# Attention: byte-packed exponentials for the first half of the keys, with a paired-key value layout and unpacking on GpSimd

A Trainium2 kernel in raw Bass, reviewed for correctness before it was run.

## The reference

~~~python
import numpy as np
import jax
import jax.numpy as jnp
def _softmax(x, axis=-1):
    return jax.nn.softmax(x, axis=axis)
def _gelu(x):
    return jax.nn.gelu(x, approximate=True)
def _silu(x):
    return jax.nn.silu(x)
def _sigmoid(x):
    return jax.nn.sigmoid(x)
def _layernorm(x, axis=-1, eps=1e-05):
    m = jnp.mean(x, axis=axis, keepdims=True)
    v = jnp.var(x, axis=axis, keepdims=True)
    return (x - m) / jnp.sqrt(v + eps)
def _scatter_add(tgt, idx, src, axis=0):
    return tgt.at[idx].add(src)
def _segment_sum(src, seg, n):
    return jax.ops.segment_sum(src, seg, n)
kernel_name = 'mk_xattn_ffn_d1_seqx_r4_bdc1bd'
def setup_inputs(seed: int=0):
    np.random.seed(seed)
    _w = jnp.asarray
    def _rec_inputs():
        import jax
        import jax.numpy as jnp
        _rk = jax.random.key(seed)
        x = 7.22e-05 + 1 * jax.random.normal(jax.random.fold_in(_rk, 1), (4, 512, 512), jnp.float32)
        _lenS = 512 - jax.random.randint(jax.random.fold_in(_rk, 7), (4,), 0, max(1, 512 // 4) + 1, jnp.int32)
        _lenS2 = 1601 - jax.random.randint(jax.random.fold_in(_rk, 8), (4,), 0, max(1, 1601 // 4) + 1, jnp.int32)
        _ctx_2048P = jax.random.normal(jax.random.fold_in(_rk, 11), (4, 16, 512), jnp.float32)
        _ctx_2048c = jax.random.dirichlet(jax.random.fold_in(_rk, 511), 0.3 * jnp.ones((16,), jnp.float32), (4, 1601))
        _ctx_2048t = jnp.einsum('bsk,bkd->bsd', _ctx_2048c, _ctx_2048P)
        _ctx_2048t = _ctx_2048t * jax.lax.rsqrt(jnp.mean(jnp.square(_ctx_2048t)) + 1e-12) * 0.953939
        ctx_2048 = -0.000514642 + 1.00011 * (_ctx_2048t + 0.3 * jax.random.normal(jax.random.fold_in(_rk, 611), (4, 1601, 512), jnp.float32))
        return (x, ctx_2048)
    x, ctx_2048 = _rec_inputs()
    def _L0_xattn_setup():
        import jax, jax.numpy as jnp
        import numpy as np
        D_MODEL = 512
        NUM_HEADS = 16
        HEAD_DIM = D_MODEL // NUM_HEADS
        def _fq_sym(x, axis):
            s = jnp.max(jnp.abs(x), axis=axis, keepdims=True) / 127.0
            s = jnp.maximum(s, 1e-08)
            q = jnp.clip(jnp.round(x / s), -127.0, 127.0) * s
            return x + jax.lax.stop_gradient(q - x)
        def _fq_unsigned(x, axis):
            s = jnp.max(x, axis=axis, keepdims=True) / 255.0
            s = jnp.maximum(s, 1e-08)
            q = jnp.clip(jnp.round(x / s), 0.0, 255.0) * s
            return x + jax.lax.stop_gradient(q - x)
        key = jax.random.key(seed)
        ks = jax.random.split(key, 8)
        B, N, M, C = (2, 512, 128, D_MODEL)
        return {'x': jax.random.normal(ks[0], (B, N, C), jnp.float32), 'cond': jax.random.normal(ks[1], (B, M, C), jnp.float32), 'Wq': jax.random.normal(ks[2], (C, C), jnp.float32) * 0.02, 'bq': jnp.zeros((C,), jnp.float32), 'Wkv': jax.random.normal(ks[3], (C, 2 * C), jnp.float32) * 0.02, 'bkv': jnp.zeros((2 * C,), jnp.float32), 'Wp': jax.random.normal(ks[4], (C, C), jnp.float32) * 0.02, 'bp': jnp.zeros((C,), jnp.float32)}
    _L0_xattn_all = _L0_xattn_setup()
    _L0_xattn_in = {k: v for k, v in _L0_xattn_all.items() if k in ('Wq', 'bq', 'Wkv', 'bkv', 'Wp', 'bp')}
    del _L0_xattn_all
    def _L0_ffn_setup():
        import jax, jax.numpy as jnp
        import numpy as np
        BLOCK = 32
        BITS = 8
        def bf16_round(x):
            return x.astype(jnp.bfloat16).astype(jnp.float32)
        def mx_quant(x):
            s = x.shape
            xb = x.reshape(s[:-1] + (s[-1] // BLOCK, BLOCK))
            amax = jnp.max(jnp.abs(xb), axis=-1, keepdims=True)
            shared_exp = jnp.floor(jnp.log2(jnp.where(amax > 0, amax, 1.0)))
            scale = jnp.exp2(shared_exp - (BITS - 2))
            q = jnp.clip(jnp.round(xb / scale), -2.0 ** (BITS - 1), 2.0 ** (BITS - 1) - 1) * scale
            q = jnp.where(amax > 0, q, 0.0).reshape(s)
            return x + jax.lax.stop_gradient(q - x)
        def mx_linear(x, W, b):
            y = jnp.einsum('btk,ok->bto', mx_quant(x), mx_quant(W))
            return bf16_round(y + b)
        def mx_layernorm(x, w, b, eps=1e-05):
            mu = jnp.mean(x, axis=-1, keepdims=True)
            var = jnp.mean(jnp.square(x - mu), axis=-1, keepdims=True)
            return bf16_round((x - mu) * jax.lax.rsqrt(var + eps) * w + b)
        def mx_gelu(x):
            c = jnp.float32(0.7978845608028654)
            return bf16_round(0.5 * x * (1.0 + jnp.tanh(c * (x + 0.044715 * x * x * x))))
        key = jax.random.key(seed)
        ks = jax.random.split(key, 5)
        B, S, H = (2, 512, 512)
        inputs = jax.random.normal(ks[0], (B, S, H), dtype=jnp.float32)
        ln_w = jnp.ones((H,), dtype=jnp.float32)
        ln_b = jnp.zeros((H,), dtype=jnp.float32)
        W1 = jax.random.normal(ks[1], (4 * H, H), dtype=jnp.float32) * (1.0 / np.sqrt(H))
        b1 = jnp.zeros((4 * H,), dtype=jnp.float32)
        W2 = jax.random.normal(ks[2], (H, 4 * H), dtype=jnp.float32) * (1.0 / np.sqrt(4 * H))
        b2 = jnp.zeros((H,), dtype=jnp.float32)
        return {'inputs': inputs, 'ln_w': ln_w, 'ln_b': ln_b, 'W1': W1, 'b1': b1, 'W2': W2, 'b2': b2}
    _L0_ffn_all = _L0_ffn_setup()
    _L0_ffn_in = {k: v for k, v in _L0_ffn_all.items() if k in ('ln_w', 'ln_b', 'W1', 'b1', 'W2', 'b2')}
    del _L0_ffn_all
    return {'x': x, 'ctx_2048': ctx_2048, 'L0_xattn_Wq': _L0_xattn_in['Wq'], 'L0_xattn_bq': _L0_xattn_in['bq'], 'L0_xattn_Wkv': _L0_xattn_in['Wkv'], 'L0_xattn_bkv': _L0_xattn_in['bkv'], 'L0_xattn_Wp': _L0_xattn_in['Wp'], 'L0_xattn_bp': _L0_xattn_in['bp'], 'L0_ffn_ln_w': _L0_ffn_in['ln_w'], 'L0_ffn_ln_b': _L0_ffn_in['ln_b'], 'L0_ffn_W1': _L0_ffn_in['W1'], 'L0_ffn_b1': _L0_ffn_in['b1'], 'L0_ffn_W2': _L0_ffn_in['W2'], 'L0_ffn_b2': _L0_ffn_in['b2']}
def reference(x, ctx_2048, L0_xattn_Wq, L0_xattn_bq, L0_xattn_Wkv, L0_xattn_bkv, L0_xattn_Wp, L0_xattn_bp, L0_ffn_ln_w, L0_ffn_ln_b, L0_ffn_W1, L0_ffn_b1, L0_ffn_W2, L0_ffn_b2):
    import jax
    import jax.numpy as jnp
    def _L0_xattn_ref(x, cond, Wq, bq, Wkv, bkv, Wp, bp):
        import jax, jax.numpy as jnp
        import numpy as np
        D_MODEL = 512
        NUM_HEADS = 16
        HEAD_DIM = D_MODEL // NUM_HEADS
        def _fq_sym(x, axis):
            s = jnp.max(jnp.abs(x), axis=axis, keepdims=True) / 127.0
            s = jnp.maximum(s, 1e-08)
            q = jnp.clip(jnp.round(x / s), -127.0, 127.0) * s
            return x + jax.lax.stop_gradient(q - x)
        def _fq_unsigned(x, axis):
            s = jnp.max(x, axis=axis, keepdims=True) / 255.0
            s = jnp.maximum(s, 1e-08)
            q = jnp.clip(jnp.round(x / s), 0.0, 255.0) * s
            return x + jax.lax.stop_gradient(q - x)
        B, N, C = x.shape
        H, hd = (NUM_HEADS, HEAD_DIM)
        q = (x @ Wq + bq).reshape(1, B * N, H, hd)
        kv = (cond @ Wkv + bkv).reshape(1, -1, 2, H, hd)
        k, v = (kv[:, :, 0], kv[:, :, 1])
        scale = 1.0 / np.sqrt(hd).astype(np.float32)
        q = jnp.transpose(q * scale, (0, 2, 1, 3))
        k = jnp.transpose(k, (0, 2, 1, 3))
        v = jnp.transpose(v, (0, 2, 1, 3))
        q = _fq_sym(q, axis=-1)
        k = _fq_sym(k, axis=-1)
        v = _fq_sym(v, axis=2)
        attn = jnp.einsum('bhqd,bhkd->bhqk', q, k)
        attn = jax.nn.softmax(attn.astype(jnp.float32), axis=-1)
        attn = _fq_unsigned(attn, axis=-1)
        out = jnp.einsum('bhqk,bhkd->bhqd', attn, v)
        out = jnp.transpose(out, (0, 2, 1, 3)).reshape(B, N, C)
        return out @ Wp + bp
    def _L0_ffn_ref(inputs, ln_w, ln_b, W1, b1, W2, b2):
        import jax, jax.numpy as jnp
        import numpy as np
        BLOCK = 32
        BITS = 8
        def bf16_round(x):
            return x.astype(jnp.bfloat16).astype(jnp.float32)
        def mx_quant(x):
            s = x.shape
            xb = x.reshape(s[:-1] + (s[-1] // BLOCK, BLOCK))
            amax = jnp.max(jnp.abs(xb), axis=-1, keepdims=True)
            shared_exp = jnp.floor(jnp.log2(jnp.where(amax > 0, amax, 1.0)))
            scale = jnp.exp2(shared_exp - (BITS - 2))
            q = jnp.clip(jnp.round(xb / scale), -2.0 ** (BITS - 1), 2.0 ** (BITS - 1) - 1) * scale
            q = jnp.where(amax > 0, q, 0.0).reshape(s)
            return x + jax.lax.stop_gradient(q - x)
        def mx_linear(x, W, b):
            y = jnp.einsum('btk,ok->bto', mx_quant(x), mx_quant(W))
            return bf16_round(y + b)
        def mx_layernorm(x, w, b, eps=1e-05):
            mu = jnp.mean(x, axis=-1, keepdims=True)
            var = jnp.mean(jnp.square(x - mu), axis=-1, keepdims=True)
            return bf16_round((x - mu) * jax.lax.rsqrt(var + eps) * w + b)
        def mx_gelu(x):
            c = jnp.float32(0.7978845608028654)
            return bf16_round(0.5 * x * (1.0 + jnp.tanh(c * (x + 0.044715 * x * x * x))))
        x = bf16_round(inputs)
        residual = bf16_round(inputs)
        h = mx_layernorm(x, ln_w, ln_b)
        h = mx_linear(h, W1, b1)
        h = mx_gelu(h)
        h = mx_linear(h, W2, b2)
        return bf16_round(residual + h)
    x = x + _L0_xattn_ref(_layernorm(x, axis=-1), ctx_2048, L0_xattn_Wq, L0_xattn_bq, L0_xattn_Wkv, L0_xattn_bkv, L0_xattn_Wp, L0_xattn_bp)
    x = x + _L0_ffn_ref(_layernorm(x, axis=-1), L0_ffn_ln_w, L0_ffn_ln_b, L0_ffn_W1, L0_ffn_b1, L0_ffn_W2, L0_ffn_b2)
    return x
_drawn_inputs = setup_inputs
def setup_inputs(seed=0):
    import zlib
    import numpy as np
    out = dict(_drawn_inputs(seed))
    spreads = {'L0_xattn_bq': (0.0, 2.0),
     'L0_xattn_bkv': (0.0, 0.1),
     'L0_xattn_bp': (0.0, 0.1),
     'L0_ffn_ln_w': (1.0, 0.2),
     'L0_ffn_ln_b': (0.0, 0.1),
     'L0_ffn_b1': (0.0, 0.1),
     'L0_ffn_b2': (0.0, 0.1)}
    factors = {'L0_xattn_Wq': 7.623}
    for name, (base, spread) in spreads.items():
        noise = np.random.default_rng([zlib.crc32(name.encode()), seed]).standard_normal(out[name].shape)
        drawn = base * np.exp(spread * noise) if base else spread * noise
        out[name] = jnp.asarray(drawn.astype(out[name].dtype))
    for name, factor in factors.items():
        out[name] = (out[name] * factor).astype(out[name].dtype)
    return out
~~~

## The kernel before

This version passed the check below.

Parts that the change does not touch are left out, as marked.

~~~python
import math
from contextlib import ExitStack
import concourse.bass as bass
from concourse import mybir
F32 = mybir.dt.float32
BF16 = mybir.dt.bfloat16
FP16 = mybir.dt.float16
I32 = mybir.dt.int32
I16 = mybir.dt.int16
ALU = mybir.AluOpType
ACT = mybir.ActivationFunctionType
AX = mybir.AxisListType
ds = bass.ds
P = 128
BANK = 512
ROUND = 1.5 * 2.0 ** 23
EPS = 1e-5
TINY_SCALE = 1e-8
MX = 32
BIAS_ROWS = 96
MX_FLOOR = 2.0 ** -119
class Steps:
    def __init__(self, eng, sem, base=0):
        self.eng, self.sem, self.value = eng, sem, base
    def then_wait(self, ins):
        ins.then_inc(self.sem, 1)
        self.value = self.value + 1
        self.eng.wait_ge(self.sem, self.value)
def settle(eng, sem):
    eng.sem_inc(sem, 1)
class Phase:
# ... lines 32 to 38 left out
    def sb(self, name, shape, dt=F32):
        return self.stack.enter_context(self.nc.sbuf_tensor(f"{self.name}_{name}", shape, dt))
    def ps(self, name, shape, dt=F32):
        return self.stack.enter_context(self.nc.psum_tensor(f"{self.name}_{name}", shape, dt))
    def sem(self, name):
        return self.stack.enter_context(self.nc.semaphore(f"{self.name}_{name}"))
# ... lines 45 to 58 left out
def make_identities(nc, ident, identf):
    with Phase(nc, "ident") as ph:
        cleared, done = ph.sem("cleared"), ph.sem("done")
        block = ph.block()
        @block.gpsimd
        def _(pool):
            for m in (ident, identf):
                nc.gpsimd.memset(m[:], 0.0).then_inc(cleared, 1)
            pool.wait_ge(cleared, 2)
            for m in (ident, identf):
                nc.gpsimd.affine_select(out=m[:], in_=m[:], compare_op=ALU.not_equal, fill=1.0, base=0,
                                        pattern=[[-1, P]], channel_multiplier=1).then_inc(done, 1)
            pool.wait_ge(done, 2)
def project_queries(nc, A, identf, ident, x, wq, bq, wkv, bkv, scales, q_dram):
    T, C, H, HD = A.T, A.C, A.H, A.HD
    NT, CC = T // P, C // P
    with Phase(nc, "q") as ph:
# ... lines 76 to 86 left out
        ps_t = ph.ps("ps_t", [P, CC, P], BF16)
        qh = qf[:].rearrange("p (h d) -> p h d", d=HD)
        kv_loaded = ph.sem("wkv_loaded")
        var_ready, root_ready = ph.sem("var_ready"), ph.sem("root_ready")
# ... lines 91 to 94 left out
        qiT_copied, q_stored = ph.sem("qiT_copied"), ph.sem("q_stored")
        sp_passed = ph.sem("sp_passed")
        block = ph.block()
        @block.sync
        def _(sp):
            sp.dma_start(wkv[:], A.wkv.rearrange("(j p) n -> p j n", p=P)).then_inc(kv_loaded, 16)
            sp.dma_start(bkv[:], A.bkv.partition_broadcast(P)).then_inc(kv_loaded, 16)
            with sp.Fori(0, NT) as t:
                sp.wait_ge(qiT_copied, t + 1)
                settle(sp, sp_passed)
                sp.dma_start(q_dram.rearrange("(j p) t -> p j t", p=P)[:, :, ds(t * P, P)],
                             qiT[:, t % 2]).then_inc(q_stored, 16)
            sp.wait_ge(q_stored, 16 * NT)
            sp.wait_ge(kv_loaded, 32)
        @block.vector
        def _(dve):
# ... lines 111 to 124 left out
            def normalise(t):
                nc.vector.tensor_scalar(xn[:, t % 2, :], x[:, t, :], mean[:, ds(t, 1)], rstd[:, ds(t, 1)],
                                        ALU.subtract, ALU.mult).then_inc(xn_ready, 1)
            def quantise(t):
# ... lines 129 to 133 left out
                steps.then_wait(nc.vector.tensor_reduce(amax[:], qh, AX.X, ALU.max, apply_absolute_value=True))
                steps.then_wait(nc.vector.tensor_scalar(amax[:], amax[:], HD ** -0.5, 1.0 / 127.0,
                                                        ALU.mult, ALU.mult))
                nc.vector.tensor_scalar(scales[:, t, :, 1], amax[:], TINY_SCALE, -1.0, ALU.max, ALU.mult)
                nc.vector.tensor_scalar(scales[:, t, :, 0], amax[:], TINY_SCALE, None, ALU.max)
                steps.then_wait(nc.vector.tensor_scalar(inv[:], amax[:], TINY_SCALE, None, ALU.max))
                steps.then_wait(nc.vector.reciprocal(inv[:], inv[:]))
                steps.then_wait(nc.vector.tensor_scalar(inv[:], inv[:], HD ** -0.5, None, ALU.mult))
                steps.then_wait(nc.vector.tensor_tensor(qh, qh, over(inv[:], HD), ALU.mult))
                dve.wait_ge(qiT_ready, t)
                nc.vector.tensor_scalar(qi[:], qf[:], ROUND, ROUND, ALU.add, ALU.subtract).then_inc(qi_ready, 1)
# ... lines 145 to 225 left out
def quantise_ffn_weights(nc, A, ident, arena, x, wq, bq, w1_dram, w2_dram, bias_dram):
    C, F = A.C, A.F
    CC, FC = C // P, F // P
    N = FC * C
    B = N // MX
    with Phase(nc, "w") as ph:
# ... lines 232 to 240 left out
        GROUP = 8
# ... lines 242 to 284 left out
        def _(pe):
            for g, group in enumerate(groups):
# ... lines 287 to 289 left out
                for n, (m, src, _dst) in enumerate(group):
                    last = nc.tensor.transpose(ps_t[:, g % 4, n, :], wi[m][:, src:src + P], ident[:])
                last.then_inc(turned, 1)
        @block.scalar
        def _(act):
            for g, group in enumerate(groups):
                m, _src, dst = group[0]
                act.wait_ge(turned, g + 1)
                nc.scalar.activation(wT[m][:, dst:dst + GROUP * P].rearrange("p (n k) -> p n k", k=P),
                                     ps_t[:, g % 4], ACT.Copy).then_inc(copied, 1)
def project_keys_values(nc, A, identf, ident, wkv, bkv, v32, vmax, k_dram, v_dram):
    K, C, H, HD = A.K, A.C, A.H, A.HD
    CC = C // P
    NT = -(-K // P)
    FULL = K // P
    REST = K - FULL * P
    GROUP = 5
    GROUPS = FULL // GROUP
    assert NT == FULL + 1 and FULL % GROUP == 0 and GROUPS % 2 == 0
    with Phase(nc, "kv") as ph:
# ... lines 310 to 340 left out
        def _(sp):
# ... lines 342 to 344 left out
            def store(g, gu):
                sp.wait_ge(kT_copied, GROUP * g + GROUP)
                settle(sp, sp_passed)
                sp.dma_start(k_cols[:, :, ds(g * (GROUP * P), GROUP * P)], stage[:, gu]).then_inc(k_stored[gu], 16)
                sp.dma_start(v_rows[:, ds(g * GROUP, GROUP), :], v32[:, ds(g * GROUP, GROUP), :]).then_inc(v_stored, 16)
            k_cols = k_dram.rearrange("s (j p) n -> p (s j) n", p=P)
            v_rows = v_dram.rearrange("t p c -> p t c")
# ... lines 352 to 363 left out
            sp.wait_ge(cT_ready, GROUP * (GROUPS - 1))
            sp.dma_start(ctx[0:REST, GROUPS % 2, 0, :], A.ctx[FULL * P:K, :]).then_inc(c_loaded, 16)
            store(GROUPS - 2, 0)
            store(GROUPS - 1, 1)
            sp.wait_ge(v_taken, NT)
            sp.dma_start(v_rows[0:REST, FULL, :], v32[0:REST, FULL, :]).then_inc(v_stored, 16)
            sp.wait_ge(kT_copied, NT)
            sp.dma_start(k_cols[:, :, FULL * P:K], stage[:, 0, :, 0:REST]).then_inc(k_stored[0], 16)
            sp.wait_ge(k_stored[0], 16 * (GROUPS // 2 + 1))
            sp.wait_ge(k_stored[1], 16 * (GROUPS // 2))
# ... lines 374 to 385 left out
        def _(pe):
            def turn_ctx(g, gu, i):
                t = g * GROUP + i
                r = rows(t)
                if i == 0:
                    pe.wait_ge(c_loaded, g * 16 + 16)
                if not isinstance(t, int) or t:
                    pe.wait_ge(cT_copied, t)
                for j in range(CC):
# ... lines 395 to 397 left out
            def project(t, u, first=False):
                r = rows(t)
                pe.wait_ge(cT_copied, t + 1)
                for ps, ready, taken, col in ((ps_k, k_ready, k_taken, 0), (ps_v, v_ready, v_taken, C)):
                    if not first:
                        pe.wait_ge(taken, t - 1)
                    for j in range(CC):
# ... lines 405 to 415 left out
            def group(g, gu, first=False):
                for i in range(GROUP):
                    t = g * GROUP + i
                    turn_ctx(g, gu, i + 1) if i + 1 < GROUP else turn_ctx(g + 1, 1 - gu, 0)
                    project(t, (gu + i) % 2, first=first and i < 1)
                    if not (first and i == 0):
                        turn_parts(t - 1)
            turn_ctx(0, 0, 0)
# ... lines 424 to 427 left out
            group(GROUPS - 1, 1)
            project(FULL, 0)
            turn_parts(FULL - 1)
            turn_parts(FULL)
        @block.vector
        def _(dve):
            nc.vector.memset(vmax[:], 0.0).then_inc(vmax_done, 1)
            def split(t):
# ... lines 436 to 445 left out
                steps.then_wait(nc.vector.tensor_tensor(heads(kf[0:r, :]), heads(kf[0:r, :]),
                                                        over(inv[0:r, :], HD), ALU.mult))
                steps.then_wait(nc.vector.tensor_scalar(kf[0:r, :], kf[0:r, :], ROUND, ROUND,
                                                        ALU.add, ALU.subtract))
                nc.vector.tensor_tensor(heads(kq[0:r, :]), heads(kf[0:r, :]), over(kscale[0:r, :], HD),
                                        ALU.mult).then_inc(kq_ready, 1)
                dve.wait_ge(v_ready, t + 1)
# ... lines 453 to 462 left out
            split(0)
            with dve.Fori(1, FULL) as t:
                split(t)
            split(FULL)
        @block.scalar
        def _(act):
# ... lines 469 to 482 left out
            def copy_parts(t, slot, col):
# ... lines 484 to 486 left out
                nc.scalar.activation(stage[:, slot, 8:12, col:col + r], ps_t[:, 1, 0:4, 0:r],
                                     ACT.Copy).then_inc(kT_copied, 1)
            def group(half, gu, last=False):
                g = 2 * half + gu
                act.wait_ge(k_stored[gu], half * 16)
                for i in range(GROUP):
                    t = g * GROUP + i
                    parts_of(t)
                    if not (last and i == GROUP - 1):
                        copy_c(t + 2)
                    copy_parts(t, gu, i * P)
# ... lines 498 to 500 left out
            group(0, 1)
            with act.Fori(1, GROUPS // 2 - 1) as half:
                group(half, 0)
                group(half, 1)
            group(GROUPS // 2 - 1, 0)
            group(GROUPS // 2 - 1, 1, last=True)
            parts_of(FULL)
            act.wait_ge(k_stored[0], 16 * (GROUPS // 2))
            copy_parts(FULL, 0, 0)
def attention(nc, A, arena, q_dram, k_dram, v_dram, scales, v_scale, attn, zinv):
    T, K, C, H, HD = A.T, A.K, A.C, A.H, A.HD
    QT = T // P
    ROWS = H * QT
    KT = -(-K // P)
    KP = KT * P
    FULL, REST = K // P, K % P
    PAIRS = ROWS // 2
    LN255 = math.log(255.0)
    NCH = 5
    BUF = 3 * BANK
    size = [K // NCH + (c < K % NCH) for c in range(NCH)]
    start = [sum(size[:c]) for c in range(NCH)]
    assert max(size) <= BUF
    LAG = 3
    TAKE_LAG = 2
    V_PARTS = {1: (0, 13), 2: (13, 25), 3: (25, 38), 4: (38, KT)}
    HALF_TILES = 25
    HALF = HALF_TILES * P
    tiles_of_half = [slice(0, HALF_TILES), slice(HALF_TILES, KT)]
    keys_of_half = [slice(0, HALF), slice(HALF, K)]
    padded_half = [slice(0, HALF), slice(HALF, KP)]
    FIRST_OF_HALF = [0, next(c for c in range(NCH) if start[c] + size[c] > HALF)]
    at = [0]
    def view(n, dt=F32):
        words = n if dt == F32 else n // 2
        v = arena[:, at[0]:at[0] + words]
        at[0] += words
        return v if dt == F32 else v.bitcast(dt)
    s_row = view(2 * K).rearrange("p (u k) -> p u k", u=2)
    k_parts = view(2 * K, BF16).rearrange("p (u k) -> p u k", u=2)
    n16 = view(2 * KP, I16).rearrange("p (u k) -> p u k", u=2)
    VP = 3
    VT = KT // VP
    assert VT * VP == KT
    with Phase(nc, "a") as ph:
        nT = ph.sb("nT", [P, 2, KT, P], FP16)
        q_rep = ph.sb("q_rep", [P, 2, T], BF16)
        v_head = ph.sb("v_head", [P, 2, KT, HD], FP16)
        v_raw = ph.sb("v_raw", [P, KT, HD])
        inv = ph.sb("inv", [P, C])
        row_scale = ph.sb("row_scale", [P, 2, 2])
        part_max = ph.sb("part_max", [P, 2, NCH])
        row_max = ph.sb("row_max", [P, 2])
        bias = ph.sb("bias", [P, 2])
        zsum = ph.sb("zsum", [P, 2, ROWS])
        ps_s = ph.ps("ps_s", [P, 2, BUF])
        ps_o = ph.ps("ps_o", [P, 2, BANK])
        head_loaded = [ph.sem("even_head_loaded"), ph.sem("odd_head_loaded")]
        raw_loaded, v_scaled, v_rounded = ph.sem("raw_loaded"), ph.sem("v_scaled"), ph.sem("v_rounded")
        reduced, inv_ready, raw_cleared = ph.sem("reduced"), ph.sem("inv_ready"), ph.sem("raw_cleared")
        scores_ready, scores_taken = ph.sem("scores_ready"), ph.sem("scores_taken")
        row_max_ready, bias_ready = ph.sem("row_max_ready"), ph.sem("bias_ready")
        exp_done = [ph.sem("first_exp_done"), ph.sem("second_exp_done")]
        turned = [[ph.sem("even_first_turned"), ph.sem("even_second_turned")],
                  [ph.sem("odd_first_turned"), ph.sem("odd_second_turned")]]
        values_done, o_taken = ph.sem("values_done"), ph.sem("o_taken")
        scale_ready, pad_done, steps_sem = ph.sem("scale_ready"), ph.sem("pad_done"), ph.sem("vector_steps")
        sp_passed = ph.sem("sp_passed")
        pool_passed = ph.sem("pool_passed")
        block = ph.block()
        def after_first(eng, sem, value):
            if not isinstance(value, int) or value > 0:
                eng.wait_ge(sem, value)
        @block.sync
        def _(sp):
            v_rows = v_dram.rearrange("t p c -> p t c")
            def load(h, slot, s):
                sp.dma_start(k_parts[s * HD:(s + 1) * HD, slot, :],
                             k_dram[s, ds(h * HD, HD), :]).then_inc(head_loaded[slot], 16)
                sp.dma_start(q_rep[s * HD:(s + 1) * HD, slot, :],
                             q_dram[ds(h * HD, HD), :]).then_inc(head_loaded[slot], 16)
            def load_values(h):
                sp.dma_start(v_raw[:, 0:FULL, :], v_rows[:, 0:FULL, ds(h * HD, HD)]).then_inc(raw_loaded, 16)
                sp.dma_start(v_raw[0:REST, FULL, :], v_rows[0:REST, FULL, ds(h * HD, HD)]).then_inc(raw_loaded, 16)
            def turn(pair, u):
                row = pair * 2 + u
                after_first(sp, values_done, row - 1)
                settle(sp, sp_passed)
                for half in range(2):
                    sp.wait_ge(exp_done[half], row + 1)
                    settle(sp, sp_passed)
                    sp.dma_start_transpose(nT[:, u, tiles_of_half[half]],
                                           n16[:, u, padded_half[half]].bitcast(FP16)).then_inc(turned[u][half], 16)
            def next_head(h, slot, step):
                if step == 0:
                    sp.wait_ge(scores_ready, (h - 1) * (QT * NCH))
                if step < 3:
                    settle(sp, sp_passed)
                    load(h, slot, step)
                if step == 3:
                    sp.wait_ge(v_rounded, h * VP)
                    settle(sp, sp_passed)
                    load_values(h)
            PP = QT // 2
            def rows_of_head(h, slot, last=False):
                for i in range(PP):
                    for u in range(2):
                        turn(h * PP + i, u)
                        step = 2 * i + u - 2
                        if not last and 0 <= step < 4:
                            next_head(h + 1, 1 - slot, step)
            for s in range(3):
# ... lines 613 to 626 left out
            rows_of_head(H - 2, 0)
            rows_of_head(H - 1, 1, last=True)
        @block.tensor
        def _(pe):
            def scores(row, c, b, slot, q):
                after_first(pe, scores_taken, row * NCH + (c - 1))
                for n0 in range(0, size[c], BANK):
                    w = min(BANK, size[c] - n0)
                    last = nc.tensor.matmul(ps_s[:, b, n0:n0 + w], q,
                                            k_parts[0:3 * HD, slot, start[c] + n0:start[c] + n0 + w],
                                            start=True, stop=True)
                last.then_inc(scores_ready, 1)
            def values(row, u, v_slot, part):
                lo, hi = V_PARTS[part]
                if lo == 0:
                    pe.wait_ge(turned[u][0], (row - u) * 8 + 16)
                    after_first(pe, o_taken, row - 1)
                if lo == HALF_TILES:
                    pe.wait_ge(turned[u][1], (row - u) * 8 + 16)
                for j in range(lo, hi):
                    last = nc.tensor.matmul(ps_o[:, u, 0:HD], nT[:, u, j, :], v_head[:, v_slot, j, :],
                                            start=(j == 0), stop=(j == KT - 1))
                if hi == KT:
                    last.then_inc(values_done, 1)
            def row_of_scores(row, token, u, slot, v_slot):
                q = q_rep[0:3 * HD, slot, ds(token * P, P)]
                for c in range(NCH):
                    scores(row, c, (u + c) % 2, slot, q)
                    if c in V_PARTS and not (isinstance(row, int) and row < LAG):
                        values(row - LAG, (u - LAG) % 2, v_slot, c)
            PP = QT // 2
            def rows_of_head(h, slot, loaded):
                pe.wait_ge(head_loaded[slot], loaded * 96)
                for i in range(2):
                    for u in range(2):
                        t = 2 * i + u
                        if t == LAG:
                            pe.wait_ge(v_rounded, (h + 1) * VP)
                        row_of_scores(h * QT + t, t, u, slot, 1 - slot if t < LAG else slot)
                with pe.Fori(2, PP) as i:
                    for u in range(2):
                        row_of_scores(h * QT + (2 * i + u), 2 * i + u, u, slot, slot)
            for slot in range(2):
                rows_of_head(slot, slot, 1)
            with pe.Fori(1, H // 2) as hh:
                for slot in range(2):
                    rows_of_head(2 * hh + slot, slot, hh + 1)
            for row in range(ROWS - LAG, ROWS):
                for part in V_PARTS:
                    values(row, row % 2, 1, part)
        @block.vector
        def _(dve):
            def row_of_scores(row, u):
                for c in range(NCH):
                    if c in FIRST_OF_HALF:
                        after_first(dve, exp_done[FIRST_OF_HALF.index(c)], row - 1)
                    dve.wait_ge(scores_ready, row * NCH + (c + 1))
                    nc.vector.tensor_scalar(s_row[:, u, start[c]:start[c] + size[c]], ps_s[:, (u + c) % 2, 0:size[c]],
                                            1.0, None, ALU.mult, ALU.max,
                                            accum_out=part_max[:, u, c:c + 1]).then_inc(scores_taken, 1)
                dve.wait_ge(scores_taken, row * NCH + NCH)
                nc.vector.tensor_reduce(row_max[:, u:u + 1], part_max[:, u, :], AX.X, ALU.max).then_inc(row_max_ready, 1)
            steps = Steps(dve, steps_sem)
            nc.vector.memset(n16[:, :, K:KP], 0).then_inc(pad_done, 1)
            nc.vector.memset(v_raw[:, FULL, :], 0.0).then_inc(raw_cleared, 1)
            dve.wait_ge(reduced, 1)
            steps.then_wait(nc.vector.tensor_scalar(v_scale[:], v_scale[:], 1.0 / 127.0, TINY_SCALE,
                                                    ALU.mult, ALU.max))
            nc.vector.reciprocal(inv[:], v_scale[:]).then_inc(inv_ready, 1)
            for row in range(4):
                row_of_scores(row, row % 2)
            with dve.Fori(2, PAIRS) as pair:
                for u in range(2):
                    row_of_scores(2 * pair + u, u)
            for half in range(2):
                dve.wait_ge(exp_done[half], ROWS)
            steps.then_wait(nc.vector.tensor_tensor(zinv[:], zsum[:, 0], zsum[:, 1], ALU.add))
            steps.then_wait(nc.vector.reciprocal(zinv[:], zinv[:]))
        @block.scalar
        def _(act):
            def exponent(row, u):
                act.wait_ge(bias_ready, row + 1)
                for half in range(2):
                    keys = keys_of_half[half]
                    after_first(act, turned[u][half], (row - u) * 8)
                    nc.scalar.activation(n16[:, u, keys], s_row[:, u, keys], ACT.Exp, scale=row_scale[:, u, 0:1],
                                         bias=bias[:, u:u + 1],
                                         accum_out=zsum[:, half, ds(row, 1)]).then_inc(exp_done[half], 1)
            def take_output(row, u):
                act.wait_ge(values_done, row + 1)
                nc.scalar.activation(attn[:, row % QT, ds(row // QT * HD, HD)], ps_o[:, u, 0:HD],
                                     ACT.Copy, scale=2.0 ** 24).then_inc(o_taken, 1)
            act.wait_ge(pad_done, 1)
            for row in range(4):
                exponent(row, row % 2)
                if row >= TAKE_LAG:
                    take_output(row - TAKE_LAG, row % 2)
            with act.Fori(2, PAIRS) as pair:
                for u in range(2):
                    exponent(2 * pair + u, u)
                    take_output(2 * pair + u - TAKE_LAG, u)
            for row in range(ROWS - TAKE_LAG, ROWS):
                take_output(row, row % 2)
        @block.gpsimd
        def _(pool):
            def take_scales(row, u):
                after_first(pool, exp_done[1], row - 1)
                settle(pool, pool_passed)
                nc.gpsimd.tensor_copy(row_scale[:, u, :], scales[:, row % QT, row // QT, :]).then_inc(scale_ready, 1)
            def maximum(row, u):
                take_scales(row, u)
                pool.wait_ge(row_max_ready, row + 1)
                pool.wait_ge(scale_ready, row + 1)
                settle(pool, pool_passed)
                nc.gpsimd.tensor_scalar(bias[:, u:u + 1], row_max[:, u:u + 1], row_scale[:, u, 1:2], LN255,
                                        ALU.mult, ALU.add).then_inc(bias_ready, 1)
            def scale_values(h, part):
                if part == 0:
                    pool.wait_ge(raw_loaded, h * 32 + 32)
                    settle(pool, pool_passed)
                tiles_of = v_raw[:, part * VT:(part + 1) * VT, :]
                nc.gpsimd.tensor_tensor(tiles_of, tiles_of, inv[:, ds(h * HD, HD)].unsqueeze(1).to_broadcast([P, VT, HD]),
                                        ALU.mult).then_inc(v_scaled, 1)
            def round_values(h, v_slot, part):
                pool.wait_ge(v_scaled, h * VP + (part + 1))
                if part == 0 and not (isinstance(h, int) and h < 2):
                    pool.wait_ge(values_done, (h - 1) * QT)
                settle(pool, pool_passed)
                nc.gpsimd.tensor_scalar(v_head[:, v_slot, part * VT:(part + 1) * VT, :],
                                        v_raw[:, part * VT:(part + 1) * VT, :], ROUND, ROUND,
                                        ALU.add, ALU.subtract).then_inc(v_rounded, 1)
            PP = QT // 2
            BEFORE = 4
            def rows_of_head(h, slot):
                with pool.Fori(0, BEFORE) as i:
                    for u in range(2):
                        maximum(h * QT + (2 * i + u), u)
                for part in range(VP):
                    maximum(h * QT + 2 * (BEFORE + part), 0)
                    scale_values(h + 1, part)
                    maximum(h * QT + 2 * (BEFORE + part) + 1, 1)
                    round_values(h + 1, 1 - slot, part)
                for i in range(BEFORE + VP, PP):
                    for u in range(2):
                        maximum(h * QT + (2 * i + u), u)
            def first_rows():
                for row in range(2 * BEFORE):
                    maximum(row, row % 2)
                for part in range(VP):
                    maximum(2 * (BEFORE + part), 0)
                    scale_values(1, part)
                    maximum(2 * (BEFORE + part) + 1, 1)
                    round_values(1, 1, part)
                for row in range(2 * (BEFORE + VP), QT):
                    maximum(row, row % 2)
            nc.gpsimd.partition_all_reduce(v_scale[:], v_scale[:], P, bass.bass_isa.ReduceOp.max).then_inc(reduced, 1)
            pool.wait_ge(inv_ready, 1)
            for part in range(VP):
                scale_values(0, part)
            for part in range(VP):
                round_values(0, 0, part)
            first_rows()
            with pool.Fori(0, H // 2 - 1) as hh:
                rows_of_head(2 * hh + 1, 1)
                rows_of_head(2 * hh + 2, 0)
            with pool.Fori((H - 1) * PP, H * PP) as pair:
                for u in range(2):
                    maximum(2 * pair + u, u)
def project_and_normalise(nc, A, identf, ident, attn, zinv, v_scale, x1, resid, hT, loads):
    T, C = A.T, A.C
    NT, CC, B = T // P, C // P, C // MX
    with Phase(nc, "o") as ph:
        wp = ph.sb("wp", [P, CC, C])
        bp, ln_w, ln_b = (ph.sb(n, [P, C]) for n in ("bp", "ln_w", "ln_b"))
        xb = ph.sb("xb", [P, 4, C])
        scaled = ph.sb("scaled", [P, 2, C])
        aT = ph.sb("aT", [P, 2, CC, P])
        stats = ph.sb("stats", [P, 2, NT, 6])
        mean, var_eps, root, rec, rstd = (
            ph.sb(n, [P, 2, NT]) for n in ("mean", "var_eps", "root", "rec", "rstd"))
        hf = ph.sb("hf", [P, 2, C])
        h = ph.sb("h", [P, 2, C], BF16)
        hw = ph.sb("hw", [P, C])
# ... lines 810 to 821 left out
        hq_ready, hT_ready, hT_copied = ph.sem("hq_ready"), ph.sem("hT_ready"), ph.sem("hT_copied")
        sp_passed, next_loaded = ph.sem("sp_passed"), ph.sem("next_loaded")
        block = ph.block()
        @block.sync
        def _(sp):
# ... lines 827 to 829 left out
            with sp.Fori(0, 2) as t:
                sp.dma_start(xb[:, ds(2 * t, 2), :], A.x[ds(t * (2 * P), 2 * P), :].rearrange(
                    "(i p) c -> p i c", p=P)).then_inc(x_loaded, 16)
                sp.wait_ge(x_loaded, t * 16 + 16)
                settle(sp, sp_passed)
            for sb, dram in loads:
                sp.dma_start(sb, dram).then_inc(next_loaded, 16)
            with sp.Fori(2, NT // 2) as t:
                sp.wait_ge(x1_ready, 2 * t - 2)
                settle(sp, sp_passed)
                sp.dma_start(xb[:, ds(t % 2 * 2, 2), :], A.x[ds(t * (2 * P), 2 * P), :].rearrange(
                    "(i p) c -> p i c", p=P)).then_inc(x_loaded, 16)
                sp.wait_ge(x_loaded, t * 16 + 16)
                settle(sp, sp_passed)
            sp.wait_ge(next_loaded, 16 * len(loads))
        @block.gpsimd
        def _(pool):
            pool.wait_ge(w_loaded, 64)
            pool.wait_ge(joined, 2)
            for i in range(2):
                nc.gpsimd.tensor_tensor(scaled[:, i, :], attn[:, i, :], v_scale[:], ALU.mult).then_inc(scaled_ready, 1)
            def add_bias(t):
                pool.wait_ge(x_loaded, t * 16 + 16)
                for i in range(2):
                    nc.gpsimd.tensor_tensor(xb[:, (t % 2) * 2 + i, :], xb[:, (t % 2) * 2 + i, :], bp[:],
                                            ALU.add).then_inc(xb_ready, 1)
            with pool.Fori(0, NT // 2 - 1) as t:
                add_bias(t)
                for i in range(2):
                    pool.wait_ge(joined, 2 * t + (i + 3))
                    pool.wait_ge(aT_ready, 2 * t + (i + 1))
                    nc.gpsimd.tensor_tensor(scaled[:, i, :], attn[:, 2 * t + (i + 2), :], v_scale[:],
                                            ALU.mult).then_inc(scaled_ready, 1)
            add_bias(NT // 2 - 1)
            def affine(t):
                pool.wait_ge(hf_ready, t + 1)
                nc.gpsimd.tensor_tensor(hf[:, t % 2, :], hf[:, t % 2, :], ln_w[:], ALU.mult).then_inc(hw_ready, 1)
                pool.wait_ge(hw_ready, t + 1)
                if not (isinstance(t, int) and t < 2):
                    pool.wait_ge(hq_ready, t - 1)
                nc.gpsimd.tensor_tensor(h[:, t % 2, :], hf[:, t % 2, :], ln_b[:], ALU.add).then_inc(h_ready, 1)
            affine(0)
            affine(1)
# ... lines 873 to 875 left out
        def _(pe):
# ... lines 877 to 891 left out
            def pair_of_tiles(i):
                for u in range(2):
                    t = 2 * i + u
                    turn(t + 2, u)
                    if not (isinstance(t, int) and t == 0):
                        pe.wait_ge(x1_ready, t)
                    project(t + 1, 1 - u)
# ... lines 899 to 903 left out
            def turn_h(t, u):
                pe.wait_ge(hq_ready, t + 1)
                if not (isinstance(t, int) and t == 0):
                    pe.wait_ge(hT_copied, t)
                for j in range(CC):
# ... lines 909 to 916 left out
        def _(act):
# ... lines 918 to 928 left out
            with act.Fori(0, NT) as t:
                act.wait_ge(hT_ready, t + 1)
                nc.scalar.activation(hT[:, :, ds(t * P, P)], ps_h[:], ACT.Copy).then_inc(hT_copied, 1)
        @block.vector
        def _(dve):
# ... lines 934 to 946 left out
            def join(t):
                out = attn[:, t, :].rearrange("p (h d) -> p h d", d=A.HD)
                by_row = zinv[:].rearrange("p (h t) -> p t h", t=NT)[:, t, :]
                nc.vector.tensor_tensor(out, out, over(by_row, A.HD), ALU.mult).then_inc(joined, 1)
            with dve.Fori(0, NT) as t:
                join(t)
# ... lines 953 to 968 left out
            def normalise(t):
                if not (isinstance(t, int) and t < 2):
                    dve.wait_ge(h_ready, t - 1)
                nc.vector.tensor_scalar(hf[:, t % 2, :], resid[:, t, :], mean[:, 1, ds(t, 1)],
                                        rstd[:, 1, ds(t, 1)], ALU.subtract, ALU.mult).then_inc(hf_ready, 1)
            def quantise(t):
                dve.wait_ge(h_ready, t + 1)
# ... lines 976 to 990 left out
def feed_forward(nc, A, ident, x1, resid, hT, w1T, w2T, parts, out):
    T, C, F = A.T, A.C, A.F
    NT, CC, FC, B = T // P, C // P, F // P, F // MX
    NB = F // BANK
    with Phase(nc, "f") as ph:
# ... lines 996 to 1016 left out
        def _(sp):
            with sp.Fori(0, NT) as t:
                sp.wait_ge(o_ready, t + 1)
                settle(sp, sp_passed)
                sp.dma_start(out[ds(t * P, P), :], o[:, t % 2, :]).then_inc(o_stored, 16)
            sp.wait_ge(o_stored, 16 * NT)
        @block.tensor
# ... lines 1024 to 1117 left out
        def _(pool):
            with pool.Fori(0, NT) as t:
                pool.wait_ge(y_rounded, t + 1)
                pool.wait_ge(o_stored, t * 16)
                nc.gpsimd.tensor_tensor(o[:, t % 2, :], x1[:, t, :], y[:, t % 2, :], ALU.add).then_inc(o_ready, 1)
def build(nc, A, out):
    T, K, C, F, H = A.T, A.K, A.C, A.F, A.H
    NT = T // P
    NK = -(-K // P)
    q_dram = nc.dram_tensor("q_transposed", (C, T), BF16, kind="Internal").ap()
    k_dram = nc.dram_tensor("k_parts_transposed", (3, C, K), BF16, kind="Internal").ap()
    v_dram = nc.dram_tensor("v", (NK, P, C), F32, kind="Internal").ap()
    w1_dram = nc.dram_tensor("w1_transposed", (P, F * C // P), BF16, kind="Internal").ap()
    w2_dram = nc.dram_tensor("w2_transposed", (P, F * C // P), BF16, kind="Internal").ap()
    bias_dram = nc.dram_tensor("bias_parts", (BIAS_ROWS, F + C), BF16, kind="Internal").ap()
    with ExitStack() as stack:
        def sb(name, shape, dt=F32):
            return stack.enter_context(nc.sbuf_tensor(name, shape, dt))
# ... lines 1136 to 1141 left out
        with nc.sbuf_tensor("wkv", [P, C // P, 2 * C], F32) as wkv, nc.sbuf_tensor("bkv", [P, 2 * C], F32) as bkv:
            with nc.sbuf_tensor("x", [P, NT, C], F32) as x, nc.sbuf_tensor("wq", [P, C // P, C], F32) as wq, \
                    nc.sbuf_tensor("bq", [P, C], F32) as bq:
# ... lines 1145 to 1147 left out
        with ExitStack() as attn_scope:
            attn = attn_scope.enter_context(nc.sbuf_tensor("attn", [P, NT, C], F32))
            zinv = attn_scope.enter_context(nc.sbuf_tensor("zinv", [P, H * NT], F32))
            attention(nc, A, arena[:], q_dram, k_dram, v_dram, scales, v_scale, attn, zinv)
            at = [0]
            def view(words, dt=F32):
                v = arena[:, at[0]:at[0] + words]
                at[0] += words
# ... lines 1156 to 1164 left out
_INS = ["x", "ctx_2048", "L0_xattn_Wq", "L0_xattn_bq", "L0_xattn_Wkv", "L0_xattn_bkv", "L0_xattn_Wp", "L0_xattn_bp",
# ... lines 1166 to 1180 left out
def kernel(**inputs):
# ... lines 1182 to 1187 left out
    for name in _INS:
        a = _np.ascontiguousarray(inputs[name])
        arrays[f"in_{name}_dram"] = a
        tensors[name] = nc.dram_tensor(f"in_{name}_dram", a.shape, _mybir.dt.from_np(a.dtype),
                                       kind="ExternalInput").ap()
    shape = inputs["x"].shape
    out = nc.dram_tensor("out_0_dram", shape, _mybir.dt.float32, kind="ExternalOutput").ap()
# ... lines 1195 to 1198 left out
~~~

## The change

The quantised softmax numerators lie between 0 and 255, so the first 3328 keys of each row are written as bytes, and two neighbouring keys are transposed as one 16-bit word. This halves the DMA transpose work for that half. GpSimd then splits each transposed word into its low and high byte and widens them into the FP16-viewed `nT` tiles. The value rows are loaded in the matching even/odd key order, so the PV matmuls need no other change.

~~~diff
--- before.py
+++ after.py
@@ -6,8 +6,10 @@
 BF16 = mybir.dt.bfloat16
 FP16 = mybir.dt.float16
 I32 = mybir.dt.int32
 I16 = mybir.dt.int16
+U16 = mybir.dt.uint16
+U8 = mybir.dt.uint8
 ALU = mybir.AluOpType
 ACT = mybir.ActivationFunctionType
 AX = mybir.AxisListType
 ds = bass.ds
@@ -522,29 +524,34 @@
     start = [sum(size[:c]) for c in range(NCH)]
     assert max(size) <= BUF
     LAG = 3
     TAKE_LAG = 2
-    V_PARTS = {1: (0, 13), 2: (13, 25), 3: (25, 38), 4: (38, KT)}
-    HALF_TILES = 25
+    V_PARTS = {1: (0, 13), 2: (13, 26), 3: (26, 39), 4: (39, KT)}
+    WORDS = 13
+    HALF_TILES = 2 * WORDS
     HALF = HALF_TILES * P
-    tiles_of_half = [slice(0, HALF_TILES), slice(HALF_TILES, KT)]
+    WIDE = KP - HALF
     keys_of_half = [slice(0, HALF), slice(HALF, K)]
-    padded_half = [slice(0, HALF), slice(HALF, KP)]
     FIRST_OF_HALF = [0, next(c for c in range(NCH) if start[c] + size[c] > HALF)]
     at = [0]
     def view(n, dt=F32):
         words = n if dt == F32 else n // 2
         v = arena[:, at[0]:at[0] + words]
         at[0] += words
         return v if dt == F32 else v.bitcast(dt)
+    words_T = view(2 * WORDS * P, U16).rearrange("p (u k) -> p u k", u=2)
     s_row = view(2 * K).rearrange("p (u k) -> p u k", u=2)
     k_parts = view(2 * K, BF16).rearrange("p (u k) -> p u k", u=2)
-    n16 = view(2 * KP, I16).rearrange("p (u k) -> p u k", u=2)
+    n16 = view(2 * WIDE, I16).rearrange("p (u k) -> p u k", u=2)
+    n8 = view(HALF, U16).bitcast(U8).rearrange("p (u k) -> p u k", u=2)
     VP = 3
     VT = KT // VP
     assert VT * VP == KT
     with Phase(nc, "a") as ph:
         nT = ph.sb("nT", [P, 2, KT, P], FP16)
+        bytes_T = words_T.bitcast(U8).rearrange("p u (w e) -> p u w e", e=2)
+        low_T, high_T = ([nT[:, u, e * WORDS:(e + 1) * WORDS, :].rearrange("p t q -> p (t q)").bitcast(I16)
+                          for u in range(2)] for e in range(2))
         q_rep = ph.sb("q_rep", [P, 2, T], BF16)
         v_head = ph.sb("v_head", [P, 2, KT, HD], FP16)
         v_raw = ph.sb("v_raw", [P, KT, HD])
         inv = ph.sb("inv", [P, C])
@@ -560,8 +567,9 @@
         reduced, inv_ready, raw_cleared = ph.sem("reduced"), ph.sem("inv_ready"), ph.sem("raw_cleared")
         scores_ready, scores_taken = ph.sem("scores_ready"), ph.sem("scores_taken")
         row_max_ready, bias_ready = ph.sem("row_max_ready"), ph.sem("bias_ready")
         exp_done = [ph.sem("first_exp_done"), ph.sem("second_exp_done")]
+        unpacked = ph.sem("unpacked")
         turned = [[ph.sem("even_first_turned"), ph.sem("even_second_turned")],
                   [ph.sem("odd_first_turned"), ph.sem("odd_second_turned")]]
         values_done, o_taken = ph.sem("values_done"), ph.sem("o_taken")
         scale_ready, pad_done, steps_sem = ph.sem("scale_ready"), ph.sem("pad_done"), ph.sem("vector_steps")
@@ -573,25 +581,34 @@
                 eng.wait_ge(sem, value)
         @block.sync
         def _(sp):
             v_rows = v_dram.rearrange("t p c -> p t c")
+            v_pairs = v_dram.rearrange("t p c -> (t p) c")[0:HALF, :].rearrange("(t p e) c -> p e t c", p=P, e=2)
             def load(h, slot, s):
                 sp.dma_start(k_parts[s * HD:(s + 1) * HD, slot, :],
                              k_dram[s, ds(h * HD, HD), :]).then_inc(head_loaded[slot], 16)
                 sp.dma_start(q_rep[s * HD:(s + 1) * HD, slot, :],
                              q_dram[ds(h * HD, HD), :]).then_inc(head_loaded[slot], 16)
             def load_values(h):
-                sp.dma_start(v_raw[:, 0:FULL, :], v_rows[:, 0:FULL, ds(h * HD, HD)]).then_inc(raw_loaded, 16)
+                for e in range(2):
+                    sp.dma_start(v_raw[:, e * WORDS:(e + 1) * WORDS, :],
+                                 v_pairs[:, e, :, ds(h * HD, HD)]).then_inc(raw_loaded, 16)
+                sp.dma_start(v_raw[:, HALF_TILES:FULL, :],
+                             v_rows[:, HALF_TILES:FULL, ds(h * HD, HD)]).then_inc(raw_loaded, 16)
                 sp.dma_start(v_raw[0:REST, FULL, :], v_rows[0:REST, FULL, ds(h * HD, HD)]).then_inc(raw_loaded, 16)
             def turn(pair, u):
                 row = pair * 2 + u
+                after_first(sp, unpacked, row - 1)
+                settle(sp, sp_passed)
+                sp.wait_ge(exp_done[0], row + 1)
+                settle(sp, sp_passed)
+                sp.dma_start_transpose(words_T[:, u, :].rearrange("p (t q) -> p t q", q=P).bitcast(FP16),
+                                       n8[:, u, :].bitcast(FP16)).then_inc(turned[u][0], 16)
                 after_first(sp, values_done, row - 1)
                 settle(sp, sp_passed)
-                for half in range(2):
-                    sp.wait_ge(exp_done[half], row + 1)
-                    settle(sp, sp_passed)
-                    sp.dma_start_transpose(nT[:, u, tiles_of_half[half]],
-                                           n16[:, u, padded_half[half]].bitcast(FP16)).then_inc(turned[u][half], 16)
+                sp.wait_ge(exp_done[1], row + 1)
+                settle(sp, sp_passed)
+                sp.dma_start_transpose(nT[:, u, HALF_TILES:KT], n16[:, u, :].bitcast(FP16)).then_inc(turned[u][1], 16)
             def next_head(h, slot, step):
                 if step == 0:
                     sp.wait_ge(scores_ready, (h - 1) * (QT * NCH))
                 if step < 3:
@@ -638,9 +655,9 @@
                 last.then_inc(scores_ready, 1)
             def values(row, u, v_slot, part):
                 lo, hi = V_PARTS[part]
                 if lo == 0:
-                    pe.wait_ge(turned[u][0], (row - u) * 8 + 16)
+                    pe.wait_ge(unpacked, row + 1)
                     after_first(pe, o_taken, row - 1)
                 if lo == HALF_TILES:
                     pe.wait_ge(turned[u][1], (row - u) * 8 + 16)
                 for j in range(lo, hi):
@@ -686,9 +703,9 @@
                                             accum_out=part_max[:, u, c:c + 1]).then_inc(scores_taken, 1)
                 dve.wait_ge(scores_taken, row * NCH + NCH)
                 nc.vector.tensor_reduce(row_max[:, u:u + 1], part_max[:, u, :], AX.X, ALU.max).then_inc(row_max_ready, 1)
             steps = Steps(dve, steps_sem)
-            nc.vector.memset(n16[:, :, K:KP], 0).then_inc(pad_done, 1)
+            nc.vector.memset(n16[:, :, K - HALF:WIDE], 0).then_inc(pad_done, 1)
             nc.vector.memset(v_raw[:, FULL, :], 0.0).then_inc(raw_cleared, 1)
             dve.wait_ge(reduced, 1)
             steps.then_wait(nc.vector.tensor_scalar(v_scale[:], v_scale[:], 1.0 / 127.0, TINY_SCALE,
                                                     ALU.mult, ALU.max))
@@ -705,12 +722,11 @@
         @block.scalar
         def _(act):
             def exponent(row, u):
                 act.wait_ge(bias_ready, row + 1)
-                for half in range(2):
-                    keys = keys_of_half[half]
+                for half, out in enumerate((n8[:, u, :], n16[:, u, 0:K - HALF])):
                     after_first(act, turned[u][half], (row - u) * 8)
-                    nc.scalar.activation(n16[:, u, keys], s_row[:, u, keys], ACT.Exp, scale=row_scale[:, u, 0:1],
+                    nc.scalar.activation(out, s_row[:, u, keys_of_half[half]], ACT.Exp, scale=row_scale[:, u, 0:1],
                                          bias=bias[:, u:u + 1],
                                          accum_out=zsum[:, half, ds(row, 1)]).then_inc(exp_done[half], 1)
             def take_output(row, u):
                 act.wait_ge(values_done, row + 1)
@@ -739,11 +755,21 @@
                 pool.wait_ge(scale_ready, row + 1)
                 settle(pool, pool_passed)
                 nc.gpsimd.tensor_scalar(bias[:, u:u + 1], row_max[:, u:u + 1], row_scale[:, u, 1:2], LN255,
                                         ALU.mult, ALU.add).then_inc(bias_ready, 1)
+            def unpack(row, u):
+                pool.wait_ge(turned[u][0], (row - u) * 8 + 16)
+                after_first(pool, values_done, row - 1)
+                settle(pool, pool_passed)
+                nc.gpsimd.tensor_copy(low_T[u], bytes_T[:, u, :, 0])
+                nc.gpsimd.tensor_copy(high_T[u], bytes_T[:, u, :, 1]).then_inc(unpacked, 1)
+            def maximum_and_unpack(row, u):
+                maximum(row, u)
+                if not (isinstance(row, int) and row == 0):
+                    unpack(row - 1, 1 - u)
             def scale_values(h, part):
                 if part == 0:
-                    pool.wait_ge(raw_loaded, h * 32 + 32)
+                    pool.wait_ge(raw_loaded, h * 64 + 64)
                     settle(pool, pool_passed)
                 tiles_of = v_raw[:, part * VT:(part + 1) * VT, :]
                 nc.gpsimd.tensor_tensor(tiles_of, tiles_of, inv[:, ds(h * HD, HD)].unsqueeze(1).to_broadcast([P, VT, HD]),
                                         ALU.mult).then_inc(v_scaled, 1)
@@ -759,27 +785,27 @@
             BEFORE = 4
             def rows_of_head(h, slot):
                 with pool.Fori(0, BEFORE) as i:
                     for u in range(2):
-                        maximum(h * QT + (2 * i + u), u)
+                        maximum_and_unpack(h * QT + (2 * i + u), u)
                 for part in range(VP):
-                    maximum(h * QT + 2 * (BEFORE + part), 0)
+                    maximum_and_unpack(h * QT + 2 * (BEFORE + part), 0)
                     scale_values(h + 1, part)
-                    maximum(h * QT + 2 * (BEFORE + part) + 1, 1)
+                    maximum_and_unpack(h * QT + 2 * (BEFORE + part) + 1, 1)
                     round_values(h + 1, 1 - slot, part)
                 for i in range(BEFORE + VP, PP):
                     for u in range(2):
-                        maximum(h * QT + (2 * i + u), u)
+                        maximum_and_unpack(h * QT + (2 * i + u), u)
             def first_rows():
                 for row in range(2 * BEFORE):
-                    maximum(row, row % 2)
+                    maximum_and_unpack(row, row % 2)
                 for part in range(VP):
-                    maximum(2 * (BEFORE + part), 0)
+                    maximum_and_unpack(2 * (BEFORE + part), 0)
                     scale_values(1, part)
-                    maximum(2 * (BEFORE + part) + 1, 1)
+                    maximum_and_unpack(2 * (BEFORE + part) + 1, 1)
                     round_values(1, 1, part)
                 for row in range(2 * (BEFORE + VP), QT):
-                    maximum(row, row % 2)
+                    maximum_and_unpack(row, row % 2)
             nc.gpsimd.partition_all_reduce(v_scale[:], v_scale[:], P, bass.bass_isa.ReduceOp.max).then_inc(reduced, 1)
             pool.wait_ge(inv_ready, 1)
             for part in range(VP):
                 scale_values(0, part)
@@ -790,9 +816,10 @@
                 rows_of_head(2 * hh + 1, 1)
                 rows_of_head(2 * hh + 2, 0)
             with pool.Fori((H - 1) * PP, H * PP) as pair:
                 for u in range(2):
-                    maximum(2 * pair + u, u)
+                    maximum_and_unpack(2 * pair + u, u)
+            unpack(ROWS - 1, 1)
 def project_and_normalise(nc, A, identf, ident, attn, zinv, v_scale, x1, resid, hT, loads):
     T, C = A.T, A.C
     NT, CC, B = T // P, C // P, C // MX
     with Phase(nc, "o") as ph:
~~~

## The check

The check is the build for the chip, then a run in the instruction-level simulator with its race detector on. The run must end, and the outputs must be finite and agree with the reference within bounds. The ways it can end:

A. it passes
B. a data race: two accesses to the same memory (SBUF, PSUM or DRAM) that nothing orders, a PSUM bank conflict among them
C. a semaphore race: a wait that different increments can meet, or an increment or clear that is not ordered with a wait and can change what the wait sees
D. deadlock or hang: instructions wait on each other for ever, whether the build finds the cycle, the simulator stops, or the run times out
E. NaN or inf turns up in an output or on the way
F. wrong values: finite, but they differ from the reference by more than the check allows
G. a read of memory that was never written or still holds another tile's data, or an access out of bounds
H. the build refuses the kernel: no space, an operand or instruction that the hardware rules do not allow, or a check of the builder such as low-precision accumulation
I. the chip stops the program with an error

## The review, before the run

**Sizes.** K = 6404, KT = 51, ROWS = 256, HALF = 3328, WIDE = 3200. The arena now holds 1664 + 12808 + 6404 + 3200 + 1664 = 25740 words, exactly the old total. `n8` is 2 × 3328 bytes and fits its view. The two transposes cover 13 and 25 tiles. The pad memset covers columns 3076..3199 of `n16`. Each `n8` row is fully written. Safe.

**Key order.** Word `t*128+p` holds keys `256t+2p` and `256t+2p+1`. The low bytes go to `nT` tiles 0..12 and the high bytes to tiles 13..25. `"(t p e) c -> p e t c"` loads v row `256t+2p+e` into tile `13e+t`. These agree. Tiles 26..50 keep plain order.

**Loads.** Four DMAs per head give 64, matching `h * 64 + 64`. Reloading still waits for `v_rounded`.

**words_T.** SP writes row r after `after_first(sp, unpacked, row - 1)`, so row r−2 is already unpacked. Pool reads after `turned[u][0] >= (row-u)*8+16`. The first copy has no increment. The second copy, behind it on the same engine, carries `unpacked`, and each Q7 core finishes its share of the first before the second.

**nT.** Pool writes tiles 0..25 after `values_done >= row-1`. PE reads them after `unpacked >= row+1`. Tiles 26..50 are ordered by `values_done` and `turned[u][1]`, and part 3 starts at 26 = HALF_TILES.

**n8, n16, s_row.** ACT reuses each half after its own `turned` count for row r−2. FIRST_OF_HALF stays [0, 2], and chunk 2, which crosses column 3328, has both waits ahead of it. Safe.

**Semaphores.** Successive transposes on one `turned` semaphore are serialised through ACT's wait. No two are in flight on the same semaphore.

**Deadlock.** Pool does maximum(r), then unpack(r−1). The unpack needs values(r−3), which PE runs during scores(r). That needs unpack(r−3), finished at Pool step r−2. SP's turn(r−1) needs unpack(r−3), also finished. Row 0 skips the unpack, and the tail `unpack(ROWS - 1, 1)` waits for 2048 and 254, both reached. The next head's value loads are issued after turn 5 and used at step 8. No cycle.

**Numerics.** The largest exponential is 255 plus a small error, so it rounds to 255 and fits a byte. `zsum` stays FP32. The widened I16 values 0..255 are FP16 subnormals, as before.

**Least trusted place.** `n8[:, u, :].bitcast(FP16)` feeds `dma_start_transpose`, and the destination is also viewed as FP16. Formerly each word was an integer 0..255, a finite subnormal. Now the odd key's byte is the high byte of the FP16 pattern, holding the sign, all five exponent bits and the top two mantissa bits.

A high byte of 124..127 or 252..255 sets every exponent bit, so the word reads as Inf or NaN. Every row has a key quantised to 255. Where that key is odd and below 3328, the word is 0xFFxx, a NaN. About a quarter of the 32768 query-head rows should have this, so the first row tile of 128 queries almost surely does.

The chip would only move bits, and the Trainium skill (DMA: Bandwidth & Descriptors) limits the transpose to 2-byte float dtypes, which explains the view. A simulator that checks float operands for finite values would stop at the first such transpose. No line keeps these patterns out of the FP16 view. If the transfer is treated as raw bits, the bytes are read back as U8 and the result is right.

**Smaller doubts.** The low copy lacks its own increment, which a strict race detector could dislike. The width-changing bitcasts of sliced access patterns must be accepted by the builder. A simulator that quiets signalling NaNs would alter bytes.

A 0.40, B 0.05, C 0.01, D 0.03, E 0.41, F 0.04, G 0.02, H 0.03, I 0.01

Forecast: E.

## The result

The version produced NaN or inf.

~~~text
NonfiniteError: arena has 25 nan elements, 0.011737530048076924%
~~~

## The repair

A later version passed the same check. Against the failing version:

~~~diff
--- before.py
+++ after.py
@@ -595,20 +595,20 @@
                 sp.dma_start(v_raw[:, HALF_TILES:FULL, :],
                              v_rows[:, HALF_TILES:FULL, ds(h * HD, HD)]).then_inc(raw_loaded, 16)
                 sp.dma_start(v_raw[0:REST, FULL, :], v_rows[0:REST, FULL, ds(h * HD, HD)]).then_inc(raw_loaded, 16)
             def turn(pair, u):
                 row = pair * 2 + u
                 after_first(sp, unpacked, row - 1)
                 settle(sp, sp_passed)
                 sp.wait_ge(exp_done[0], row + 1)
                 settle(sp, sp_passed)
-                sp.dma_start_transpose(words_T[:, u, :].rearrange("p (t q) -> p t q", q=P).bitcast(FP16),
-                                       n8[:, u, :].bitcast(FP16)).then_inc(turned[u][0], 16)
+                sp.dma_start_transpose(words_T[:, u, :].rearrange("p (t q) -> p t q", q=P),
+                                       n8[:, u, :].bitcast(U16)).then_inc(turned[u][0], 16)
                 after_first(sp, values_done, row - 1)
                 settle(sp, sp_passed)
                 sp.wait_ge(exp_done[1], row + 1)
                 settle(sp, sp_passed)
                 sp.dma_start_transpose(nT[:, u, HALF_TILES:KT], n16[:, u, :].bitcast(FP16)).then_inc(turned[u][1], 16)
             def next_head(h, slot, step):
                 if step == 0:
                     sp.wait_ge(scores_ready, (h - 1) * (QT * NCH))
                 if step < 3:
~~~

## Why

**Cause.** The fault is in the first-half transpose of `turn`:
`sp.dma_start_transpose(words_T[:, u, :].rearrange("p (t q) -> p t q", q=P).bitcast(FP16), n8[:, u, :].bitcast(FP16))`.
Both operands are declared FP16, but each 16-bit element is a pair of unrelated bytes.

**The arithmetic of one word.** ScalarE writes `n8` as U8, with values 0..255. The even key's byte is the low byte of a word and the odd key's byte is the high byte. As FP16, the high byte holds the sign, the five exponent bits and the top two mantissa bits.

When the odd key's value is 124..127 or 252..255, all five exponent bits are set. The word is then Inf if the mantissa is zero, which needs 124 or 252 above a low byte of 0. Otherwise it is NaN.

Such values are to be expected. The bias adds `LN255` to the negated scaled row maximum, so the largest key of every row comes out near 255. If that key is odd and lies in the first 3328 keys, the word's high byte is 0xFE or 0xFF, which is NaN whatever the low byte holds.

**Why the old layout was finite.** Each exponential used to fill its own `I16` word. Its values 0..255 are the patterns 0x0000..0x00FF, which are FP16 zero and finite subnormals. The second half still works this way.

**How the message identifies the operand.** 25 elements at 0.01173753 per cent means 212992 elements were checked. That is 128 × 1664, the size of one `u` slot of `n8` or of `words_T` seen in 16-bit elements (13 tiles of 128).

Both views lie in `arena`, which the message names. The second-half source would be 128 × 3200 = 409600 elements. The byte views that Pool reads also have 212992 elements, but as U8 they cannot be NaN. The 25 bad words over 128 queries are of the order expected if about one row in four has its maximum at an odd key of this half.

**The repair.** It changes only the declared type. The source becomes `n8[:, u, :].bitcast(U16)`, and the destination drops `.bitcast(FP16)` and keeps the U16 type `words_T` was created with. Addresses, shapes, semaphores and byte order are unchanged, and a 16-bit integer has no NaN pattern.

This is a true declaration of the data and does not mask bad numbers, because no value was ever wrong as a byte. The repaired version passes, so by this check the paired-key layout, the unpacking, the value order and the waits were sound, and the builder accepts a U16 transpose. The diff contains no other change.

**Not settled.** The message does not say whether the source or the destination was checked, nor which row was in flight. It is also not shown whether the simulator would have delivered the same bytes through the FP16 view without the check.

## On a chip

Probably only the checker objects: the Trainium skill (DMA: Bandwidth & Descriptors) describes the transpose as reordering data in the crossbar, and source and destination have the same type, so no cast is asked for. Nothing shown measures an FP16-declared transpose of NaN patterns on a chip, so harm there is unproven either way. The same page lists only bf16 and fp16 for the transpose on its ucode path, and no run shown tries the U16 form on a chip.

## The review in hindsight

The forecast was right, though narrowly, at 0.41 against 0.40 for a pass. The deciding step was "Now the odd key's byte is the high byte of the FP16 pattern", followed by the count that every row has a value quantised to 255 and about a quarter of them fall on an odd key of this half. It compared this with the earlier words, which were finite subnormals, and so found the one property the packing had lost.

One inference was not established: that the transpose's limit to 2-byte float types, which the page states for its ucode path, "explains the view". The repaired version passes with U16 on both sides, so the FP16 view was not needed to get through the build. The remaining doubt, whether the simulator checks float operands of a DMA transpose, could not be closed from the code.

## What to carry to other kernels

When integers or packed bytes are moved under a float view, check every bit pattern the data can take, not only the values it means. Integers 0..255 alone in a 16-bit word are FP16 zero or finite subnormals, but a byte placed in the high half can set all the exponent bits and read as NaN or Inf. After a packing change, recheck every bitcast left on the old path and declare pure data movement with an integer type where the builder and the chip's type rules take it; here the builder took U16 for a DMA transpose, which no run shown tried on a chip.
